# A change to a kernel

A Trainium2 kernel in raw Bass. Each change is traced through the code before it is run; then its result is given, and at the end why.

## The inputs

From the reference program:

~~~python
kernel_name = 'mk_conv_attn_hybrid_d2_conv_nchw128_r4_6133c3'
~~~

The reference program's inputs, by name, type and shape:

~~~text
x: float32 [16, 32, 56, 56]
L0_conv_w2: float32 [32, 32, 1, 3]
L0_conv_p6w: float32 [1, 32, 7, 1]
L0_conv_w7: float32 [32, 1, 1, 5]
L0_conv_w8: float32 [32, 1, 5, 5]
L0_conv_p9w: float32 [1, 1, 7, 32]
L1_attn_Wq: float32 [32, 32]
L1_attn_bq: float32 [32]
L1_attn_Wk: float32 [32, 32]
L1_attn_bk: float32 [32]
L1_attn_Wv: float32 [32, 32]
L1_attn_bv: float32 [32]
L1_ffn_router_w: float32 [32, 8]
L1_ffn_router_b: float32 [8]
L1_ffn_expert_w: float32 [8, 32, 32]
L1_ffn_expert_b: float32 [8, 32]
~~~

## The kernel

This version passes the check below. Parts that the changes do not touch are left out, as marked.

~~~python
import math
from contextlib import ExitStack
from typing import NamedTuple
import numpy as np
import concourse.bass as bass
from concourse import mybir
F32 = mybir.dt.float32
F16 = mybir.dt.float16
ALU = mybir.AluOpType
ACT = mybir.ActivationFunctionType
AX = mybir.AxisListType
N, C, H, W = 16, 32, 56, 56
P = 128
G = P // C
NG = N // G
T = H * W
TILE = 448
NT = T // TILE
TR = TILE // W
NC = -(-T // P)
LAST = T - (NC - 1) * P
NP = NC // 2
E = 8
GN_EPS, LN_EPS = 1e-5, 1e-5
XW, XTOP, XLEFT = W + 6, 4, 6
XLEN = (H + 2 * XTOP) * XW + 12
XS_LEN = XLEN - 2 * (G - 1)
YW, YTOP, YLEFT = W + 4, 3, 2
YLEN = (H + 2 * YTOP) * YW + 8
YS_LEN = (H + YTOP) * YW + 4
GR = 2 * XW
ORDER_0, ORDER = 15, 55
ORDER_F = 29
class Places(NamedTuple):
    TK: object
    XH: object
    Y16: object
    US: object
    SQ: object
    KS: object
def newton_rsqrt(link, eng, r, v, t):
    link(eng.tensor_tensor(t, r, r, ALU.mult))
    link(eng.tensor_tensor(t, t, v, ALU.mult))
    link(eng.tensor_scalar(t, t, -0.5, 1.5, ALU.mult, ALU.add))
    return link(eng.tensor_tensor(r, r, t, ALU.mult))
def build_program(nc, x, wts, out):
    def scratch(name, shape, dt):
        return nc.dram_tensor(name, shape, dt, kind="Internal").ap()
    scr = {
        "res": scratch("residual", (N, P, NC * C), F32),
        "val": scratch("values", (N, P, NC * C), F32),
        "ks": scratch("key_stacks", (N, P, T), F16),
        "us": scratch("query_stacks", (N, P, T), F16),
        "sums": scratch("sums", (N, P, T), F32),
        "tokens": scratch("tokens", (N, P, NC * C), F32),
        "ident": wts["ident"],
    }
    prepare(nc, x, wts, scr)
    attend(nc, scr)
    finish(nc, wts, scr, out)
def prepare(nc, x, wts, scr):
    with ExitStack() as ctx:
        def sb(name, shape, dt=F32):
            return ctx.enter_context(nc.sbuf_tensor("sb_" + name, shape, dt))
        def ps(name, shape, dt=F32):
            return ctx.enter_context(nc.psum_tensor(name, shape, dt))
        def sem(name):
            return ctx.enter_context(nc.semaphore(name))
        ident = sb("ident", [P, P])
        ident16 = sb("ident16", [P, P], F16)
# ... lines 71 to 88 left out
        TT = sb("TT", [P, 2, 4 * G, P])
        stacks = sb("stacks", [P, G * XS_LEN])
        XS = stacks[:].rearrange("p (n l) -> p n l", n=G)
        stacks2 = sb("stacks2", [P, G * YS_LEN])
        T2S = stacks2[:].rearrange("p (n l) -> p n l", n=G)
        XI = T2[:, 0:T]
        TM = stacks2[:, 0:G * NC * C]
        def token_places(tk, xh, yu, ks):
            return Places(tk, xh, yu.rearrange("p (k s c) -> p k s c", k=NC, s=G), yu[:, 0:T],
                          ks[:, 0:2 * NC * C].bitcast(F32).rearrange("p (k c) -> p k c", c=C), ks)
        TK, XH = sb("TK", [P, NC, C]), sb("XH", [P, NC, C])
        YU, KS = sb("YU", [P, NC * P], F16), sb("KS", [P, T], F16)
# ... lines 101 to 128 left out
        block = ctx.enter_context(nc.Block())
        x_g = x.rearrange("(g n) c h w -> g (n c) (h w)", n=G)
        tok_g = scr["tokens"].rearrange("(g n) p f -> g p n f", n=G)
        def image(name, r):
            return scr[name][bass.ds(r, 1)].rearrange("a p f -> (a p) f")
        NW = 14
        KSETS = 4
        TSETS = G * NT + NT
        HALVES = (range(0, 4), range(4, NT))
        def steps(eng, step):
            step(0, True, False, True)
            with eng.Fori(0, NG - 2) as i:
                step(i + 1, True, True, True)
            step(NG - 1, True, True, False)
            step(NG, False, True, False)
        def xrows(ap, row, col, rows=TR):
            a = row * XW + col
            return ap[..., a:a + rows * XW].rearrange("p (r w) -> p r w", w=XW)[:, :, 0:W]
        def yrows(ap, row, col, rows=TR):
            a = row * YW + col
            return ap[..., a:a + rows * YW].rearrange("p (r w) -> p r w", w=YW)[:, :, 0:W]
        @block.sync
        def _(sp):
            def load(g):
                sp.dma_start(XI, x_g[bass.ds(g, 1)].rearrange("a p t -> (a p) t")).then_inc(x_in, 16)
            load(0)
            for dst, name in ((ident, "ident"), (ident16, "ident16"), (eye4, "eye4"), (w8s, "w8s"), (w8e, "w8e"),
                              (w7e, "w7e")):
                sp.dma_start(dst[:], wts[name]).then_inc(w_in, 16)
            sp.dma_start(p6[:], wts["p6"]).then_inc(w_in, 16)
            sp.dma_start(p9[:].rearrange("p a c -> p (a c)"), wts["p9"]).then_inc(w_in, 16)
# ... lines 160 to 167 left out
            def load_tokens(r):
                sp.dma_start(TK[:].rearrange("p k c -> p (k c)"), image("tokens", r)).then_inc(tk_in, 16)
            def store(m, n, z=first, alone=False):
                r = m * G + n
                sp.wait_ge(res_ready, r + 1)
                sp.dma_start(image("res", r), z.TK.rearrange("p k c -> p (k c)")).then_inc(res_out, 16)
                sp.wait_ge(val_ready, r + 1)
                sp.dma_start(image("val", r), z.XH.rearrange("p k c -> p (k c)")).then_inc(val_out, 16)
                if n + 1 < G and not alone:
                    if n == 0:
                        sp.wait_ge(tok_out, m * 16 + 16)
                    sp.wait_ge(res_out, m * G * 16 + (n + 1) * 16)
                    load_tokens(r + 1)
                sp.wait_ge(ks_ready, m * G * KSETS + (n + 1) * KSETS)
                sp.dma_start(image("ks", r), z.KS).then_inc(ks_out, 16)
                sp.wait_ge(u_ready, m * G * NT + (n + 1) * NT)
                sp.dma_start(image("us", r), z.US).then_inc(us_out, 16)
            def step(g, new, old, more):
                m = g - 1
                if new:
                    sp.wait_ge(xp_ready, g + 1)
                    if old:
                        sp.wait_ge(conv5_full, g * NT)
                    for n in range(G):
                        for s in range(G):
                            sp.dma_start(XS[C * s:C * s + C, n, :],
                                         Xp[C * n:C * n + C, 2 * s:2 * s + XS_LEN]).then_inc(xs_in, 16)
                if old and not new:
                    for n in range(G):
                        store(m, n, own[n], True)
                    return
                if old:
                    store(m, 0)
                if new:
                    sp.wait_ge(t2_ready, g * NT + NT)
                    if old:
                        sp.wait_ge(tok_out, m * 16 + 16)
                    for n in range(G):
                        for s in range(G):
                            sp.dma_start(T2S[C * s:C * s + C, n, :],
                                         T2[C * n:C * n + C, YW * s:YW * s + YS_LEN]).then_inc(t2s_in, 16)
                if old:
                    store(m, 1)
                    store(m, 2)
                if more:
                    sp.wait_ge(taps_done, g + 1)
                    sp.wait_ge(t2s_in, g * 16 * G * G + 16 * G * G)
                    load(g + 1)
                if old:
                    store(m, 3)
# ... lines 218 to 296 left out
            def step(g, new, old, more):
                m = g - 1
                def keys_of(n):
                    return [(turn_keys, m, n, s) for s in range(KSETS)] if old else []
                def queries_of(n):
                    return [(queries, m, n, i) for i in range(NT)] if old else []
                def run(parts):
                    for part, *args in parts:
                        part(*args)
                if not new:
                    for n in range(G):
                        for s in range(KSETS):
                            turn_keys(m, n, s, own[n])
                        for i in range(NT):
                            queries(m, n, i, own[n])
                    return
                run(keys_of(0))
                run(queries_of(0))
                if new:
                    pe.wait_ge(xs_in, g * 16 * G * G + 16 * G * G)
                    for i in range(NT):
                        conv3(g, i)
                    between = {(0, 1): keys_of(1), (1, 0): queries_of(1)[0:4], (1, 1): queries_of(1)[4:7],
                               }
                    turn_stack(g, 0, 0)
                    turn_stack(g, 0, 1)
                    for n in range(G):
                        for h in range(2):
                            part = between.get((n, h), [])
                            inside = len(HALVES[h])
                            correlate(g, n, h, part[0:inside])
                            run(part[inside:])
                            if n + 1 < G:
                                turn_stack(g, n + 1, h)
                    for i in range(2):
                        pe.wait_ge(gram_out, g * 2 + i + 1)
                        nc.tensor.matmul(psT[:, i], adder[:], (gsb, gT)[i][:], start=True, stop=True).then_inc(gram_sum, 1)
                    pe.wait_ge(lhs10_ready, g + 1)
                    pe.wait_ge(t2s_in, g * 16 * G * G + 16 * G * G)
                    between = {0: keys_of(2), 1: queries_of(2), 4: keys_of(3), 5: queries_of(3)}
                    for i in range(NT):
                        conv5(g, i, between.get(i, ()))
                    turn_output(g)
# ... lines 340 to 345 left out
            def to_t2(g, i):
                act.wait_ge(conv3_full, g * NT + i + 1)
                nc.scalar.activation(yrows(T2[:], YTOP + TR * i, YLEFT),
                                     psA[:, i % 2, 0:TILE].rearrange("p (r w) -> p r w", w=W),
                                     ACT.Copy).then_inc(t2_ready, 1)
# ... lines 351 to 366 left out
            def high_parts(m, n, z=first):
                if n >= 1 and z is first:
                    act.wait_ge(us_out, m * G * 16 + n * 16)
                act.wait_ge(xh_ready, m * G + n + 1)
                for s in (0, 2):
                    nc.scalar.activation(z.Y16[:, :, s, :], z.XH, ACT.Copy).then_inc(y_high, 1)
            def keys(m, n, z=first):
                for s in range(KSETS):
                    a = 8 * s * P
                    w = min(8 * P, T - a)
                    act.wait_ge(k_full, (m * G + n) * KSETS + s + 1)
                    nc.scalar.activation(z.KS[:, a:a + w], psQ[:, s % 3].bitcast(F16)[:, 0:w], ACT.Copy).then_inc(ks_ready, 1)
            def query_high(m, n, tiles=range(NT), z=first):
                for i in tiles:
                    act.wait_ge(q_full, (m * G + n) * NT + i + 1)
                    nc.scalar.activation(z.US[:, i * TILE:(i + 1) * TILE], psQ[:, (KSETS + i) % 3, 0:TILE],
                                         ACT.Copy).then_inc(u_hi, 1)
# ... lines 384 to 464 left out
        def _(pool):
            def step(g, new, old, more):
                if old:
                    for n in range(G):
                        pool.wait_ge(xh_ready, (g - 1) * G + n + 1)
                        z = first if new else own[n]
                        nc.gpsimd.tensor_tensor(z.TK, z.TK, z.XH, ALU.add).then_inc(res_ready, 1)
            steps(pool, step)
        @block.vector
        def _(dve):
            done = [0]
            base = [0]
            def mark(ins):
                done[0] += 1
                return ins.then_inc(order, 1)
            def settled():
                dve.wait_ge(order, base[0] + done[0])
            def link(ins):
                mark(ins)
                settled()
# ... lines 485 to 524 left out
            def normalise(g):
                dve.wait_ge(stat_std, g + 1)
                link(nc.vector.reciprocal(rs[:], rs[:]))
                newton_rsqrt(link, nc.vector, rs[:], var[:], tmp1[:])
                nc.vector.tensor_scalar(xrows(Xp[:], XTOP, XLEFT, H), xi3, mv[:, 0:1], rs[:],
                                        ALU.subtract, ALU.mult).then_inc(xp_ready, 1)
            def taps5(rows):
                for i in rows:
                    link(nc.vector.scalar_tensor_tensor(out=x3, in0=xrows(Xp[:], 2 * i, 10, H), scalar=w8e[:, i:i + 1],
                                                        in1=x3, op0=ALU.mult, op1=ALU.add))
            def per_token(a):
                return a[:].unsqueeze(2).broadcast_to([P, NC, C])
# ... lines 537 to 564 left out
            def query_low(m, n, z=first):
                for i in range(NT):
                    dve.wait_ge(u_hi, (m * G + n) * NT + i + 1)
                    v = z.US[P // 2:P, i * TILE:(i + 1) * TILE]
                    nc.vector.tensor_tensor(v, psQ[P // 2:P, (KSETS + i) % 3, 0:TILE], v, ALU.subtract).then_inc(u_ready, 1)
            def taps_row(rows):
                for i in rows:
# ... lines 572 to 595 left out
                def add(tiles):
                    for i in tiles:
                        dve.wait_ge(conv5_full, g * NT + i + 1)
                        v = X1[:, i * TILE:(i + 1) * TILE]
                        nc.vector.tensor_tensor(v, psA[:, (NT + i) % 2, 0:TILE], v, ALU.add).then_inc(x1_ready, 1)
# ... lines 601 to 656 left out
                if old:
                    dve.wait_ge(val_out, m * G * 16 + G * 16)
                if more:
                    assert done[0] == (ORDER if old else ORDER_0), done[0]
            statistics(0)
            normalise(0)
            base[0] = done[0]
            FIRST = done[0] + ORDER_0
            steps(dve, step)
def attend(nc, scr):
    with ExitStack() as ctx:
        def sb(name, shape, dt=F32):
            return ctx.enter_context(nc.sbuf_tensor("at_" + name, shape, dt))
        def ps(name, shape, dt=F32):
            return ctx.enter_context(nc.psum_tensor("at_" + name, shape, dt))
        def sem(name):
            return ctx.enter_context(nc.semaphore("at_" + name))
        B = 3
        HALF = P // 2
        NF = NC - 1
        TF = NF * P
        QUADS = NF // G
        STEPS = NT * QUADS + 1
        SU = 2 * STEPS
        XPAIRS = 2 * STEPS
        AHEAD = 6
        PRS = 6
        LOADS = 6
        KS, US, UH = sb("KS", [P, B, T], F16), sb("US", [P, B, T], F16), sb("UH", [P, B, T], F16)
        V = sb("V", [P, B, NC, C])
        O = sb("O", [P, B, T])
        PR = sb("PR", [P, PRS, 2, TILE])
        PL = sb("PL", [P, 2, 4, TILE])
        XM = sb("XM", [P, NT, NF])
        XE = sb("XE", [P, 4])
# ... lines 692 to 694 left out
        ident = sb("ident", [P, P])
# ... lines 696 to 702 left out
        o_out = [sem(f"o_out{b}") for b in range(B)]
        block = ctx.enter_context(nc.Block())
        def first_place(m):
            return 0 if m == 0 else 2 * XPAIRS + (m - 1) * (2 * XPAIRS + 1)
        def place(m, pair):
            return first_place(m) + 2 * pair + (m >= 1 and pair >= 1)
        def turn_place(m):
            return first_place(m + 1) + (2 if m + 1 < N else 0)
        def half_tiles(bank):
            return 2 * bank, min(2 * bank + 1, NT - 1)
        def pairs_of(n, s):
            m, first = (n + 1, 2 * (s + AHEAD)) if s + AHEAD < STEPS else (n + 2, 2 * (s + AHEAD - STEPS))
            return [(m, first), (m, first + 1)] if m < N else []
        def turns(n, s):
            return s + AHEAD == STEPS and n + 1 < N
        @block.sync
        def _(sp):
            def load(n):
                b = n % B
                val = scr["val"][n]
                for dst, src in ((KS[:, b], scr["ks"][n]), (US[:, b], scr["us"][n]),
                                 (UH[HALF:P, b], scr["us"][n, 0:HALF]),
                                 (V[:, b, 0:NF].rearrange("p k c -> p (k c)"), val[:, 0:NF * C]),
                                 (V[0:HALF, b, NF], val[0:HALF, NF * C:NC * C]),
                                 (V[HALF:P, b, NF], val[0:HALF, NF * C:NC * C])):
                    sp.dma_start(dst, src).then_inc(k_in[b], 16)
            def max_rows(n):
                sp.wait_ge(mrow_ready, n + 1)
                for h in range(2):
                    row = US[C * (2 * h + 1):C * (2 * h + 1) + 1, n % B]
                    sp.dma_start(row[:, 0:TF].rearrange("a (k c) -> a k c", k=NF), mrow[1:NC, h]).then_inc(m_in, 16)
                    sp.dma_start(row[:, TF:T], mrow[0:1, h, 0:HALF]).then_inc(m_in, 16)
            def store(n):
                sp.wait_ge(o_ready, n * NT + NT)
                sp.dma_start(scr["sums"][n], O[:, n % B]).then_inc(o_out[n % B], 16)
            sp.dma_start(ident[:], scr["ident"]).then_inc(c_in, 16)
            for n in range(B):
                load(n)
            max_rows(0)
            for n in range(N):
                if n + 1 < N:
                    max_rows(n + 1)
                store(n)
                if n + B < N:
                    sp.wait_ge(v_full, (n + 1) * NT)
                    load(n + B)
            for b in range(B):
                sp.wait_ge(o_out[b], 16 * len(range(b, N, B)))
        @block.tensor
        def _(pe):
# ... lines 753 to 769 left out
            def maxima(m, pair):
                b, at = m % B, place(m, pair)
                if pair == 0:
                    pe.wait_ge(k_in[b], 16 * LOADS * (m // B + 1))
                if at + 1 >= 3:
                    pe.wait_ge(x_done, at - 1)
                for j in range(2):
                    u = (US, UH)[j][HALF * j:HALF * j + HALF, b]
                    k = KS[HALF * j:HALF * j + HALF, b]
                    o = psX[:, (at + j) % 3, 0:TILE]
                    if pair < 2:
                        for h, t in enumerate(half_tiles(2 * pair + j)):
                            last = nc.tensor.matmul(o[HALF * h:HALF * h + HALF], u[:, TF:T], k[:, t * TILE:(t + 1) * TILE],
                                                    start=True, stop=True)
                    else:
                        t, c = divmod(pair - 2, NF // 2)
                        c = 2 * c + j
                        last = nc.tensor.matmul(o, u[:, c * P:(c + 1) * P], k[:, t * TILE:(t + 1) * TILE],
                                                start=True, stop=True)
                    last.then_inc(x_full, 1)
            def turn_max(m):
                at = turn_place(m)
                pe.wait_ge(x_done, at - 2)
                pe.wait_ge(negm_ready, 2 * m + 2)
                nc.tensor.transpose(psX[0:NC, at % 3, 0:P], negm[:], ident[:]).then_inc(x_full, 1)
            def sums(n, q4):
                b, (t, k) = n % B, divmod(q4, QUADS)
                pe.wait_ge(p_ready, n * SU + 2 * q4 + 4)
                if k == 0 and n * NT + t >= 1:
                    pe.wait_ge(o_ready, n * NT + t)
                for q in range(G):
                    last = nc.tensor.matmul(psV[C * q:C * q + C, 0:TILE], V[:, b, G * k + q, :],
                                            PR[:, (2 * q4 + q // 2) % PRS, q % 2, :], start=(k == 0), stop=(k == QUADS - 1))
                last.then_inc(p_used, 1)
                if k == QUADS - 1:
                    a, w = HALF * (t % 2), TILE // G
                    for q in range(G):
                        last = nc.tensor.matmul(psV[C * q:C * q + C, q * w:(q + 1) * w], V[a:a + HALF, b, NF, :],
                                                PL[a:a + HALF, n % 2, t // 2, q * w:(q + 1) * w], start=False, stop=True,
                                                skip_group_check=True)
                    last.then_inc(v_full, 1)
            def ahead(n, s):
                pairs = pairs_of(n, s)
                if pairs:
                    maxima(*pairs[0])
                if turns(n, s):
                    turn_max(n + 1)
            def behind(n, s):
                pairs = pairs_of(n, s)
                if pairs:
                    maxima(*pairs[1])
# ... lines 821 to 840 left out
        def _(act):
            def exponentials(n, i):
                at = n * SU + i
                act.wait_ge(s_full, at + 1)
                if i < 2:
                    nc.scalar.activation(PL[:, n % 2, 2 * i:2 * i + 2], psS[:, i, :, 0:TILE], ACT.Exp).then_inc(p_ready, 1)
                else:
                    quad = n * (STEPS - 1) + (i - 2) // 2
                    if quad >= 3:
                        act.wait_ge(p_used, quad - 2)
                    nc.scalar.activation(PR[:, (i - 2) % PRS], psS[:, i % 2, :, 0:TILE], ACT.Exp).then_inc(p_ready, 1)
            def keep(n, t):
                b = n % B
                if t == 0 and n >= B:
                    act.wait_ge(o_out[b], 16 * (n // B))
                act.wait_ge(v_full, n * NT + t + 1)
                nc.scalar.activation(O[:, b, t * TILE:(t + 1) * TILE], psV[:, 0:TILE], ACT.Copy).then_inc(o_ready, 1)
            exponentials(0, 0)
            exponentials(0, 1)
            for n in range(N):
                for s in range(STEPS):
                    for i in (2 * s + 2, 2 * s + 3):
                        if i < SU:
                            exponentials(n, i)
                        elif n + 1 < N:
                            exponentials(n + 1, i - SU)
                    if s >= 1 and s % QUADS == 0:
                        keep(n, s // QUADS - 1)
        @block.vector
        def _(dve):
            def maxima(m, pair):
                at = place(m, pair)
                for j in range(2):
                    dve.wait_ge(x_full, at + j + 1)
                    if pair < 2:
                        o = XE[:, 2 * pair + j:2 * pair + j + 1]
                    else:
                        t, c = divmod(pair - 2, NF // 2)
                        o = XM[:, t, 2 * c + j:2 * c + j + 1]
                    nc.vector.tensor_reduce(o, psX[:, (at + j) % 3, 0:TILE], AX.X, ALU.max).then_inc(x_done, 1)
            def max_parts(m):
                dve.wait_ge(x_done, place(m, XPAIRS - 1) + 2)
                nc.vector.tensor_reduce(negm[:, 1:NC], XM[:].rearrange("p t c -> p c t"), AX.X, ALU.max,
                                        negate=True).then_inc(negm_ready, 1)
                nc.vector.tensor_reduce(negm[:, 0:1], XE[:], AX.X, ALU.max, negate=True).then_inc(negm_ready, 1)
            def max_halves(m):
                at = turn_place(m)
                dve.wait_ge(x_full, at + 1)
                nc.vector.tensor_copy(mt[:], psX[0:NC, at % 3, 0:P]).then_inc(x_done, 1)
                dve.wait_ge(x_done, at + 1)
                nc.vector.tensor_tensor(mt[0:1, 0:HALF], mt[0:1, 0:HALF], mt[0:1, HALF:P], ALU.min).then_inc(order, 1)
                if m >= 1:
                    dve.wait_ge(m_in, 64 * m)
                dve.wait_ge(order, 2 * m + 1)
                nc.vector.tensor_copy(mrow[:, 0, :], mt[:]).then_inc(order, 1)
                dve.wait_ge(order, 2 * m + 2)
                nc.vector.tensor_tensor(mrow[:, 1, :], mt[:], mrow[:, 0, :], ALU.subtract).then_inc(mrow_ready, 1)
            def step(n, s):
                pairs = pairs_of(n, s)
                if turns(n, s):
                    max_parts(n + 1)
                    dve.wait_ge(negm_ready, 2 * n + 4)
                if pairs:
                    maxima(*pairs[0])
                if turns(n, s):
                    max_halves(n + 1)
                if pairs:
                    maxima(*pairs[1])
            for pair in range(XPAIRS):
                maxima(0, pair)
            for s in range(STEPS - AHEAD, STEPS):
                step(-1, s)
            for n in range(N):
                for s in range(STEPS):
                    step(n, s)
def finish(nc, wts, scr, out):
    with ExitStack() as ctx:
        def sb(name, shape, dt=F32):
            return ctx.enter_context(nc.sbuf_tensor("fi_" + name, shape, dt))
        def ps(name, shape, dt=F32):
            return ctx.enter_context(nc.psum_tensor("fi_" + name, shape, dt))
        def sem(name):
            return ctx.enter_context(nc.semaphore("fi_" + name))
        TP = NC * P
        NU = NP + 1
        KSETS = 4
        QSETS = -(-NC // G)
        EC = E * C
        WZ = EC + E
        ident, ident16 = sb("ident", [P, P]), sb("ident16", [P, P], F16)
        wv, wv0 = sb("wv", [P, C + 1]), sb("wv0", [P, C + 1])
        wz, wz0 = sb("wz", [P, WZ]), sb("wz0", [P, WZ])
        wz16 = sb("wz16", [P, WZ], F16)
        rev = sb("rev", [P, E])
        SUMS = sb("SUMS", [P, 2, TP])
        RES = sb("RES", [P, 2, NC, C])
        ZS = sb("ZS", [P, 2, TP], F16)
        WT = sb("WT", [P, 2, NC, E])
        OUT = sb("OUT", [P, 2, QSETS * P])
        T1 = sb("T1", [P, 4, NC, C])
        rl = sb("rl", [P, 2, NP + 1])
        XH, SQ = sb("XH", [P, NC, C]), sb("SQ", [P, NC, C])
        lsum, lvar, lrs, ltmp = (sb(n, [P, NC]) for n in ("lsum", "lvar", "lrs", "ltmp"))
        Z16 = sb("Z16", [P, NC, G, C], F16)
        LG, CAND, SEL1, SEL2 = (sb(n, [P, NC, E]) for n in ("LG", "CAND", "SEL1", "SEL2"))
        top1, top2, cmax, gap, g1, g2 = (sb(n, [P, NC]) for n in ("top1", "top2", "cmax", "gap", "g1", "g2"))
        WE = sb("WE", [P, QSETS, E, G, C])
        psO = ps("psO", [P, 2, 512])
        psK = ps("psK", [P, 2, 1024], F16)
        psE = ps("psE", [P, 2, 512])
        psB = ps("psB", [P, 2, 512])
        psL = psB[:, 1, 0:NC * E]
        names = ("w_in w_zero w_ready o_full o_done t1_ready t1_cen t1_sq t1_var t1_std xh_ready z_high z16_ready k_full zs_ready "
                 "l_full lg_ready gap_ready gap_exp gates_ready e_full we_ready half_folded folded set_done out_ready order")
        (w_in, w_zero, w_ready, o_full, o_done, t1_ready, t1_cen, t1_sq, t1_var, t1_std, xh_ready, z_high, z16_ready, k_full, zs_ready,
         l_full, lg_ready, gap_ready, gap_exp, gates_ready, e_full, we_ready, half_folded, folded, set_done, out_ready,
         order) = map(sem, names.split())
        sums_in, res_in, out_done = ([sem(f"{s}{b}") for b in range(2)] for s in ("sums_in", "res_in", "out_done"))
        block = ctx.enter_context(nc.Block())
        NW = 3 + 6 * G
        STORES = 16 * (G + 1)
        FREE_OUT = 16
        FIRST, TURN = 3, 4
        assert N % TURN == 0
        def steps(eng, step):
            for n in range(FIRST):
                step(n, n % TURN, n // 2)
            with eng.Fori(0, (N - TURN) // TURN) as i:
                for n in range(FIRST, FIRST + TURN):
                    step(i * TURN + n, n % TURN, i * 2 + n // 2)
            for n in range(N - 1, N + 1):
                step(n, n % TURN, n // 2)
        def beyond(n, k):
            return not isinstance(n, int) or n > k
        def load_weights(eng, dst, dst0, w, b, n):
            for s in range(G):
                eng.dma_start(dst[C * s + 1:C * s + C, 0:n], wts[w][1:C, :]).then_inc(w_in, 16)
                eng.dma_start(dst[C * s:C * s + 1, 0:n], wts[b]).then_inc(w_in, 16)
                eng.dma_start(dst0[C * s + 1:C * s + C, 0:n], wts[w][0:1, :].broadcast_to([C - 1, n])).then_inc(w_in, 16)
        @block.sync
        def _(sp):
            def load(n, b):
                if beyond(n, 1):
                    sp.wait_ge(o_full, n * 2 - 2)
                sp.dma_start(SUMS[:, b, 0:T], scr["sums"][bass.ds(n, 1)].rearrange(
                    "a p t -> (a p) t")).then_inc(sums_in[b], 16)
                if beyond(n, 1):
                    sp.wait_ge(t1_ready, n - 1)
                sp.dma_start(RES[:, b].rearrange("p k c -> p (k c)"), scr["res"][bass.ds(n, 1)].rearrange(
                    "a p f -> (a p) f")).then_inc(res_in[b], 16)
            def store(n, b):
                o = out[bass.ds(n, 1)].rearrange("a c h w -> (a c) (h w)")
                full = QSETS - 1
                sp.wait_ge(out_ready, n + 1)
                for q in range(G):
                    sp.dma_start(o[:, 0:full * G * P].rearrange("c (k q p) -> c k q p", q=G, p=P)[:, :, q],
                                 OUT[C * q:C * q + C, b, 0:full * P].rearrange("c (k p) -> c k p", p=P)).then_inc(
                                     out_done[b], 16)
                sp.dma_start(o[:, full * G * P:T], OUT[0:C, b, full * P:full * P + LAST]).then_inc(out_done[b], 16)
            def step(n, c, r):
                b = c % 2
                if not isinstance(n, int) or n + 1 < N:
                    load(n + 1, 1 - b)
                if beyond(n, 1):
                    store(n - 2, b)
            sp.dma_start(ident[:], wts["ident"]).then_inc(w_in, 16)
            sp.dma_start(ident16[:], wts["ident16"]).then_inc(w_in, 16)
            sp.dma_start(rev[:], wts["rev"]).then_inc(w_in, 16)
            load(0, 0)
            sp.wait_ge(w_zero, 1)
            load_weights(sp, wv, wv0, "Wv", "bv", C)
            steps(sp, step)
            store(N - 1, 1)
            for b in range(2):
                sp.wait_ge(out_done[b], STORES * (N // 2) + FREE_OUT)
        @block.tensor
        def _(pe):
            def project(n, b, r, halves):
                for h in halves:
                    if h == 0:
                        pe.wait_ge(sums_in[b], (r + 1) * 16)
                    if beyond(n, 0):
                        pe.wait_ge(o_done, n * 2 + h - 1)
                    for q in range(NP + h):
                        a = (h * NP + q) * P
                        last = nc.tensor.matmul(psO[:, h, q * (C + 1):(q + 1) * (C + 1)], SUMS[:, b, a:a + P],
                                                wv[:], start=True, stop=True)
                    last.then_inc(o_full, 1)
            def turn_tokens(n, s):
                if beyond(n, 0) or s >= 2:
                    pe.wait_ge(zs_ready, n * KSETS + s - 1)
                for q in range(min(8, NC - 8 * s)):
                    last = nc.tensor.transpose(psK[:, s % 2, q * P:(q + 1) * P],
                                               Z16[:, 8 * s + q].rearrange("p s c -> p (s c)"), ident16[:])
                last.then_inc(k_full, 1)
            def router(n, b):
                pe.wait_ge(zs_ready, n * KSETS + KSETS)
                if beyond(n, 1):
                    pe.wait_ge(out_ready, n - 1)
# ... lines 1040 to 1043 left out
            def experts(n, b, units):
                for u in units:
                    if beyond(n, 0) or u >= 2:
                        pe.wait_ge(we_ready, n * NU + (u - 1 if u >= 2 else -u))
                    for j in range(2 if u < NP else 1):
                        a = (2 * u + j) * P
                        last = nc.tensor.matmul(psE[:, u % 2, j * EC:(j + 1) * EC], ZS[:, b, a:a + P], wz16[:, 0:EC],
                                                start=True, stop=True)
                    last.then_inc(e_full, 1)
            def sums(n, c):
                for s in range(QSETS):
                    pe.wait_ge(folded, n * QSETS + s + 1)
                    if s == 0 and beyond(n, 0):
                        pe.wait_ge(out_ready, n)
                    if s == 4 and (not isinstance(n, int) or n + 1 < N):
                        pe.wait_ge(lg_ready, n + 2)
                    w = min(G, NC - G * s) * C
                    for e in range(E // 4 + 1):
                        v = (WE[:, s, e] if e < E // 4 else T1[:, c, G * s:G * s + w // C]).rearrange("p q c -> p (q c)")
                        last = nc.tensor.matmul(psB[0:w, s // 4, s % 4 * P:(s % 4 + 1) * P], v[:, 0:w], ident[:],
                                                start=(e == 0), stop=(e == E // 4))
                    last.then_inc(set_done, 1)
            def step(n, c, r):
                b = c % 2
                m, mb, mc = n - 1, 1 - b, (c - 1) % TURN
                old = beyond(n, 0)
                new = not isinstance(n, int) or n < N
                more = not isinstance(n, int) or n + 1 < N
                if more:
                    project(n + 1, mb, r + b, (0,))
                if old:
                    experts(m, mb, (2, 3, 4))
                if more:
                    project(n + 1, mb, r + b, (1,))
                if old:
                    experts(m, mb, (5, 6))
                if new:
                    pe.wait_ge(z16_ready, n + 1)
                    pe.wait_ge(z_high, n * 2 + 2)
                for s in range(KSETS):
                    if new:
                        turn_tokens(n, s)
                    if old:
                        experts(m, mb, (s + 7,))
                if new:
                    router(n, b)
                if old:
                    experts(m, mb, (11, 12))
                if new:
                    experts(n, b, (0, 1))
                if old:
                    sums(m, mc)
            pe.wait_ge(w_ready, 1)
            project(0, 0, 0, (0, 1))
            steps(pe, step)
        @block.scalar
        def _(act):
            act.wait_ge(w_zero, 1)
            load_weights(act, wz, wz0, "wz", "bz", WZ)
            def to_image(n, b, r):
                act.wait_ge(set_done, n * QSETS + QSETS)
                if beyond(n, 1):
                    act.wait_ge(out_done[b], r * STORES + FREE_OUT)
                nc.scalar.activation(OUT[:, b, 0:4 * P], psB[:, 0], ACT.Copy)
                nc.scalar.activation(OUT[:, b, 4 * P:6 * P], psB[:, 1, 0:2 * P], ACT.Copy)
                nc.scalar.activation(OUT[0:C, b, 6 * P:7 * P], psB[0:C, 1, 2 * P:3 * P], ACT.Copy).then_inc(out_ready, 1)
            def step(n, c, r):
                b = c % 2
                if not isinstance(n, int) or n < N:
                    act.wait_ge(t1_cen, n + 1)
                    nc.scalar.activation(SQ[:], XH[:], ACT.Square).then_inc(t1_sq, 1)
                    act.wait_ge(t1_var, n + 1)
                    nc.scalar.activation(lrs[:], lvar[:], ACT.Sqrt).then_inc(t1_std, 1)
                if beyond(n, 1):
                    to_image(n - 2, b, r - 1)
                if not isinstance(n, int) or n < N:
                    act.wait_ge(xh_ready, n + 1)
                    if beyond(n, 0):
                        act.wait_ge(k_full, n * KSETS)
                    for s in (0, 2):
                        nc.scalar.activation(Z16[:, :, s, :], XH[:], ACT.Copy).then_inc(z_high, 1)
                    for s in range(KSETS):
                        a = 8 * s * P
                        w = min(8 * P, TP - a)
                        act.wait_ge(k_full, n * KSETS + s + 1)
                        if s == 0 and beyond(n, 1):
                            act.wait_ge(e_full, n * NU - NU)
                        nc.scalar.activation(ZS[:, b, a:a + w], psK[:, s % 2, 0:w], ACT.Copy).then_inc(zs_ready, 1)
                    act.wait_ge(l_full, n + 1)
                    nc.scalar.activation(LG[:].rearrange("p k e -> p (k e)"), psL, ACT.Copy).then_inc(lg_ready, 1)
                    act.wait_ge(gap_ready, n + 1)
                    nc.scalar.activation(g2[:], gap[:], ACT.Exp).then_inc(gap_exp, 1)
            steps(act, step)
            to_image(N - 1, 1, (N - 1) // 2)
        @block.gpsimd
        def _(pool):
            def fold(s, h):
                w = min(G, NC - G * s)
                return nc.gpsimd.tensor_tensor(WE[:, s, 0:h, 0:w], WE[:, s, 0:h, 0:w], WE[:, s, h:2 * h, 0:w], ALU.add)
            def residual(n, c, r):
                b = c % 2
                pool.wait_ge(o_done, n * 2 + 2)
                pool.wait_ge(res_in[b], (r + 1) * 16)
                nc.gpsimd.tensor_tensor(T1[:, c], T1[:, c], RES[:, b], ALU.add).then_inc(t1_ready, 1)
            def step(n, c, r):
                b = c % 2
                if beyond(n, 0):
                    for s in range(QSETS + 1):
                        if s < QSETS:
                            pool.wait_ge(we_ready, n * NU - NU + min(2 * s + 2, NU))
                            fold(s, E // 2).then_inc(half_folded, 1)
                        if s >= 1:
                            pool.wait_ge(half_folded, n * QSETS - QSETS + s)
                            fold(s - 1, E // 4).then_inc(folded, 1)
                if not isinstance(n, int) or n + 1 < N:
                    residual(n + 1, (c + 1) % TURN, r + b)
            residual(0, 0, 0)
            steps(pool, step)
        @block.vector
        def _(dve):
            done = [0]
            base = [0]
            def mark(ins):
                done[0] += 1
                return ins.then_inc(order, 1)
            def settled():
                dve.wait_ge(order, base[0] + done[0])
            def link(ins):
                mark(ins)
                settled()
            def per_token(a, n=C):
                return a.unsqueeze(2).broadcast_to([P, a.shape[1], n])
# ... lines 1176 to 1187 left out
            def o_part(h):
                q = NP + h
                return psO[:, h, 0:q * (C + 1)].rearrange("p (k c) -> p k c", c=C + 1), rl[:, h, 0:q]
            def invert(n, h):
                o, r = o_part(h)
                dve.wait_ge(o_full, n * 2 + h + 1)
                mark(nc.vector.reciprocal(r, o[:, :, C]))
            def divide(n, c, h):
                o, r = o_part(h)
                nc.vector.tensor_tensor(T1[:, c, h * NP:h * NP + NP + h, :], o[:, :, 0:C], per_token(r),
                                        ALU.mult).then_inc(o_done, 1)
            def step(n, c, r):
                b = c % 2
# ... lines 1201 to 1207 left out
                weigh(m, mb, (0,))
                dve.wait_ge(t1_ready, n + 1)
                mark(nc.vector.tensor_reduce(lsum[:], T1[:, c], AX.X, ALU.add))
                settled()
                mark(nc.vector.tensor_scalar(lsum[:], lsum[:], 1.0 / C, None, ALU.mult))
                weigh(m, mb, (1,))
                settled()
                nc.vector.tensor_tensor(XH[:], T1[:, c], per_token(lsum[:]), ALU.subtract).then_inc(t1_cen, 1)
                weigh(m, mb, (2,))
                dve.wait_ge(t1_sq, n + 1)
                link(nc.vector.tensor_reduce(lvar[:], SQ[:], AX.X, ALU.add))
                nc.vector.tensor_scalar(lvar[:], lvar[:], 1.0 / C, LN_EPS, ALU.mult, ALU.add).then_inc(t1_var, 1)
                weigh(m, mb, (3, 4))
                dve.wait_ge(t1_std, n + 1)
                link(nc.vector.reciprocal(lrs[:], lrs[:]))
                newton_rsqrt(link, nc.vector, lrs[:], lvar[:], ltmp[:])
                link(nc.vector.tensor_tensor(XH[:], XH[:], per_token(lrs[:]), ALU.mult))
                nc.vector.memset(XH[:, :, 0:1], 1.0).then_inc(xh_ready, 1)
                dve.wait_ge(z_high, n * 2 + 1)
                mark(nc.vector.tensor_tensor(Z16[:, :, 1, :], XH[:], Z16[:, :, 0, :], ALU.subtract))
                settled()
                nc.vector.tensor_copy(Z16[:, :, 3, :], Z16[:, :, 1, :]).then_inc(z16_ready, 1)
                weigh(m, mb, range(5, NU))
                dve.wait_ge(lg_ready, n + 1)
# ... lines 1232 to 1240 left out
                link(nc.vector.tensor_reduce(top2[:], LG[:], AX.X, ALU.max))
                nc.vector.tensor_tensor(gap[:], top2[:], top1[:], ALU.subtract).then_inc(gap_ready, 1)
                mark(nc.vector.tensor_tensor(CAND[:], LG[:], per_token(top2[:], E), ALU.is_equal))
                if nxt:
# ... lines 1245 to 1257 left out
                dve.wait_ge(gap_exp, n + 1)
                link(nc.vector.tensor_scalar(g1[:], g2[:], 1.0, None, ALU.add))
                link(nc.vector.reciprocal(g1[:], g1[:]))
                mark(nc.vector.tensor_tensor(g2[:], g2[:], g1[:], ALU.mult))
                mark(nc.vector.tensor_tensor(SEL1[:], SEL1[:], per_token(g1[:], E), ALU.mult))
                settled()
                link(nc.vector.tensor_tensor(SEL2[:], SEL2[:], per_token(g2[:], E), ALU.mult))
                link(nc.vector.tensor_tensor(WT[:, b], SEL1[:], SEL2[:], ALU.add))
                assert done[0] == (ORDER_F if nxt else ORDER_F - 2), done[0]
            for b, t in enumerate((wv, wv0)):
                nc.vector.memset(t[:], 0.0).then_inc(out_done[b], FREE_OUT)
            for t in (wz, wz0):
                nc.vector.memset(t[:], 0.0)
            nc.vector.memset(SUMS[:, :, T:TP], 1.0).then_inc(w_zero, 1)
            dve.wait_ge(w_zero, 1)
            dve.wait_ge(w_in, 16 * NW)
            link(nc.vector.tensor_tensor(wv[:], wv[:], wv0[:], ALU.subtract))
            link(nc.vector.tensor_tensor(wz[:], wz[:], wz0[:], ALU.subtract))
            for s in range(G):
                nc.vector.memset(wv[C * s:C * s + 1, C:C + 1], 1.0)
            link(nc.vector.tensor_copy(wz16[:], wz[:]))
            nc.vector.tensor_tensor(wz16[P // 2:P], wz[P // 2:P], wz16[P // 2:P], ALU.subtract).then_inc(w_ready, 1)
            for h in range(2):
                invert(0, h)
                settled()
                divide(0, 0, h)
            start = done[0]
            steps(dve, step)
def layouts(i):
    w8, w7 = i["L0_conv_w8"][:, 0], i["L0_conv_w7"][:, 0, 0]
    p6, p9 = i["L0_conv_p6w"][0, :, :, 0], i["L0_conv_p9w"][0, 0]
    right, left = slice(G - 1, 2 * G - 1), slice(0, G)
    return {
        "ident": np.eye(P, dtype=np.float32),
        "ident16": np.eye(P, dtype=np.float16),
        "eye4": np.tile(np.eye(C, dtype=np.float32), (G, 1)),
        "rev": np.tile(np.arange(E, 0, -1, dtype=np.float32), (P, 1)),
        "w8s": w8[:, :, 0:G].transpose(2, 0, 1).reshape(P, 5),
        "w8e": np.tile(w8[:, :, G], (G, 1)),
        "w7e": np.tile(w7, (G, 1)),
# ... lines 1298 to 1307 left out
def kernel(**inputs):
# ... lines 1309 to 1314 left out
    aps = {n: nc.dram_tensor(n, a.shape, mybir.dt.from_np(a.dtype), kind="ExternalInput").ap()
           for n, a in arrays.items()}
    out = nc.dram_tensor("out", (N, C, H, W), F32, kind="ExternalOutput").ap()
# ... lines 1318 to 1321 left out
~~~

## The check

Each version is built for the chip and then run in the instruction-level simulator with its race detector on. The run must end, and the outputs must be finite and agree with the reference within bounds. A version can fail by a data race, a semaphore race, a deadlock, NaN or inf, wrong values, a read of memory that it has not written, or a refusal by the build. The simulator fills memory that was never written with NaN and refuses most reads of bytes that still belong to an earlier tile.

## Change 1, to the kernel above

~~~diff
--- before.py
+++ after.py
@@ -31,6 +31,23 @@
 GR = 2 * XW
 ORDER_0, ORDER = 15, 55
 ORDER_F = 29
+class Ahead(NamedTuple):
+    ident: object
+    ident16: object
+    rev: object
+    wv: object
+    wv0: object
+    wz: object
+    wz0: object
+    wz16: object
+    SUMS: object
+    RES: object
+    w_in: object
+    w_zero: object
+    w_step: object
+    w_ready: object
+    sums_in: object
+    res_in: object
 class Places(NamedTuple):
     TK: object
     XH: object
@@ -56,8 +73,21 @@
         "ident": wts["ident"],
     }
     prepare(nc, x, wts, scr)
-    attend(nc, scr)
-    finish(nc, wts, scr, out)
+    with ExitStack() as ctx:
+        ahead = finish_tensors(nc, ctx)
+        attend(nc, wts, scr, ahead)
+        finish(nc, scr, out, ahead)
+WZ = E * C + E
+FI_LOADS = 3 + 6 * G
+def finish_tensors(nc, ctx):
+    def sb(name, shape, dt=F32):
+        return ctx.enter_context(nc.sbuf_tensor("fi_" + name, shape, dt))
+    def sem(name):
+        return ctx.enter_context(nc.semaphore("fi_" + name))
+    return Ahead(sb("ident", [P, P]), sb("ident16", [P, P], F16), sb("rev", [P, E]), sb("wv", [P, C + 1]),
+                 sb("wv0", [P, C + 1]), sb("wz", [P, WZ]), sb("wz0", [P, WZ]), sb("wz16", [P, WZ], F16),
+                 sb("SUMS", [P, 2, NC * P]), sb("RES", [P, 2, NC, C]), sem("w_in"), sem("w_zero"), sem("w_step"),
+                 sem("w_ready"), [sem(f"sums_in{b}") for b in range(2)], [sem(f"res_in{b}") for b in range(2)])
 def prepare(nc, x, wts, scr):
     with ExitStack() as ctx:
         def sb(name, shape, dt=F32):
@@ -663,7 +693,7 @@
             base[0] = done[0]
             FIRST = done[0] + ORDER_0
             steps(dve, step)
-def attend(nc, scr):
+def attend(nc, wts, scr, fin):
     with ExitStack() as ctx:
         def sb(name, shape, dt=F32):
             return ctx.enter_context(nc.sbuf_tensor("at_" + name, shape, dt))
@@ -735,11 +765,30 @@
             def store(n):
                 sp.wait_ge(o_ready, n * NT + NT)
                 sp.dma_start(scr["sums"][n], O[:, n % B]).then_inc(o_out[n % B], 16)
+            def finish_weights():
+                sp.wait_ge(fin.w_zero, 1)
+                sp.dma_start(fin.ident[:], wts["ident"]).then_inc(fin.w_in, 16)
+                sp.dma_start(fin.ident16[:], wts["ident16"]).then_inc(fin.w_in, 16)
+                sp.dma_start(fin.rev[:], wts["rev"]).then_inc(fin.w_in, 16)
+                for dst, dst0, w, b, n in ((fin.wv, fin.wv0, "Wv", "bv", C), (fin.wz, fin.wz0, "wz", "bz", WZ)):
+                    for s in range(G):
+                        sp.dma_start(dst[C * s + 1:C * s + C, 0:n], wts[w][1:C, :]).then_inc(fin.w_in, 16)
+                        sp.dma_start(dst[C * s:C * s + 1, 0:n], wts[b]).then_inc(fin.w_in, 16)
+                        sp.dma_start(dst0[C * s + 1:C * s + C, 0:n], wts[w][0:1, :].broadcast_to([C - 1, n])).then_inc(
+                            fin.w_in, 16)
+            def finish_images():
+                for n in range(2):
+                    sp.wait_ge(o_out[n], 16)
+                    sp.dma_start(fin.SUMS[:, n, 0:T], scr["sums"][n]).then_inc(fin.sums_in[n], 16)
+                    sp.dma_start(fin.RES[:, n].rearrange("p k c -> p (k c)"), scr["res"][n]).then_inc(fin.res_in[n], 16)
             sp.dma_start(ident[:], scr["ident"]).then_inc(c_in, 16)
             for n in range(B):
                 load(n)
             max_rows(0)
             for n in range(N):
+                if n == B:
+                    finish_weights()
+                    finish_images()
                 if n + 1 < N:
                     max_rows(n + 1)
                 store(n)
@@ -866,6 +915,23 @@
                             exponentials(n + 1, i - SU)
                     if s >= 1 and s % QUADS == 0:
                         keep(n, s // QUADS - 1)
+        @block.gpsimd
+        def _(pool):
+            for t in (fin.wv, fin.wv0, fin.wz, fin.wz0):
+                nc.gpsimd.memset(t[:], 0.0)
+            nc.gpsimd.memset(fin.SUMS[:, :, T:NC * P], 1.0).then_inc(fin.w_zero, 1)
+            pool.wait_ge(fin.w_zero, 1)
+            pool.wait_ge(fin.w_in, 16 * FI_LOADS)
+            nc.gpsimd.tensor_tensor(fin.wv[:], fin.wv[:], fin.wv0[:], ALU.subtract).then_inc(fin.w_step, 1)
+            nc.gpsimd.tensor_tensor(fin.wz[:], fin.wz[:], fin.wz0[:], ALU.subtract).then_inc(fin.w_step, 1)
+            pool.wait_ge(fin.w_step, 2)
+            for s in range(G):
+                nc.gpsimd.memset(fin.wv[C * s:C * s + 1, C:C + 1], 1.0).then_inc(fin.w_step, 1)
+            pool.wait_ge(fin.w_step, 2 + G)
+            nc.gpsimd.tensor_copy(fin.wz16[:], fin.wz[:]).then_inc(fin.w_step, 1)
+            pool.wait_ge(fin.w_step, 3 + G)
+            nc.gpsimd.tensor_tensor(fin.wz16[P // 2:P], fin.wz[P // 2:P], fin.wz16[P // 2:P],
+                                    ALU.subtract).then_inc(fin.w_ready, 1)
         @block.vector
         def _(dve):
             def maxima(m, pair):
@@ -913,7 +979,7 @@
             for n in range(N):
                 for s in range(STEPS):
                     step(n, s)
-def finish(nc, wts, scr, out):
+def finish(nc, scr, out, fin):
     with ExitStack() as ctx:
         def sb(name, shape, dt=F32):
             return ctx.enter_context(nc.sbuf_tensor("fi_" + name, shape, dt))
@@ -926,14 +992,8 @@
         KSETS = 4
         QSETS = -(-NC // G)
         EC = E * C
-        WZ = EC + E
-        ident, ident16 = sb("ident", [P, P]), sb("ident16", [P, P], F16)
-        wv, wv0 = sb("wv", [P, C + 1]), sb("wv0", [P, C + 1])
-        wz, wz0 = sb("wz", [P, WZ]), sb("wz0", [P, WZ])
-        wz16 = sb("wz16", [P, WZ], F16)
-        rev = sb("rev", [P, E])
-        SUMS = sb("SUMS", [P, 2, TP])
-        RES = sb("RES", [P, 2, NC, C])
+        ident, ident16, rev, wv, wz16, SUMS, RES = fin.ident, fin.ident16, fin.rev, fin.wv, fin.wz16, fin.SUMS, fin.RES
+        sums_in, res_in = fin.sums_in, fin.res_in
         ZS = sb("ZS", [P, 2, TP], F16)
         WT = sb("WT", [P, 2, NC, E])
         OUT = sb("OUT", [P, 2, QSETS * P])
@@ -950,14 +1010,13 @@
         psE = ps("psE", [P, 2, 512])
         psB = ps("psB", [P, 2, 512])
         psL = psB[:, 1, 0:NC * E]
-        names = ("w_in w_zero w_ready o_full o_done t1_ready t1_cen t1_sq t1_var t1_std xh_ready z_high z16_ready k_full zs_ready "
+        names = ("o_full o_done t1_ready t1_cen t1_sq t1_var t1_std xh_ready z_high z16_ready k_full zs_ready "
                  "l_full lg_ready gap_ready gap_exp gates_ready e_full we_ready half_folded folded set_done out_ready order")
-        (w_in, w_zero, w_ready, o_full, o_done, t1_ready, t1_cen, t1_sq, t1_var, t1_std, xh_ready, z_high, z16_ready, k_full, zs_ready,
+        (o_full, o_done, t1_ready, t1_cen, t1_sq, t1_var, t1_std, xh_ready, z_high, z16_ready, k_full, zs_ready,
          l_full, lg_ready, gap_ready, gap_exp, gates_ready, e_full, we_ready, half_folded, folded, set_done, out_ready,
          order) = map(sem, names.split())
-        sums_in, res_in, out_done = ([sem(f"{s}{b}") for b in range(2)] for s in ("sums_in", "res_in", "out_done"))
+        out_done = [sem(f"out_done{b}") for b in range(2)]
         block = ctx.enter_context(nc.Block())
-        NW = 3 + 6 * G
         STORES = 16 * (G + 1)
         FREE_OUT = 16
         FIRST, TURN = 3, 4
@@ -972,11 +1031,6 @@
                 step(n, n % TURN, n // 2)
         def beyond(n, k):
             return not isinstance(n, int) or n > k
-        def load_weights(eng, dst, dst0, w, b, n):
-            for s in range(G):
-                eng.dma_start(dst[C * s + 1:C * s + C, 0:n], wts[w][1:C, :]).then_inc(w_in, 16)
-                eng.dma_start(dst[C * s:C * s + 1, 0:n], wts[b]).then_inc(w_in, 16)
-                eng.dma_start(dst0[C * s + 1:C * s + C, 0:n], wts[w][0:1, :].broadcast_to([C - 1, n])).then_inc(w_in, 16)
         @block.sync
         def _(sp):
             def load(n, b):
@@ -999,16 +1053,10 @@
                 sp.dma_start(o[:, full * G * P:T], OUT[0:C, b, full * P:full * P + LAST]).then_inc(out_done[b], 16)
             def step(n, c, r):
                 b = c % 2
-                if not isinstance(n, int) or n + 1 < N:
+                if beyond(n, 0) and (not isinstance(n, int) or n + 1 < N):
                     load(n + 1, 1 - b)
                 if beyond(n, 1):
                     store(n - 2, b)
-            sp.dma_start(ident[:], wts["ident"]).then_inc(w_in, 16)
-            sp.dma_start(ident16[:], wts["ident16"]).then_inc(w_in, 16)
-            sp.dma_start(rev[:], wts["rev"]).then_inc(w_in, 16)
-            load(0, 0)
-            sp.wait_ge(w_zero, 1)
-            load_weights(sp, wv, wv0, "Wv", "bv", C)
             steps(sp, step)
             store(N - 1, 1)
             for b in range(2):
@@ -1093,13 +1141,11 @@
                     experts(n, b, (0, 1))
                 if old:
                     sums(m, mc)
-            pe.wait_ge(w_ready, 1)
+            pe.wait_ge(fin.w_ready, 1)
             project(0, 0, 0, (0, 1))
             steps(pe, step)
         @block.scalar
         def _(act):
-            act.wait_ge(w_zero, 1)
-            load_weights(act, wz, wz0, "wz", "bz", WZ)
             def to_image(n, b, r):
                 act.wait_ge(set_done, n * QSETS + QSETS)
                 if beyond(n, 1):
@@ -1264,19 +1310,8 @@
                 link(nc.vector.tensor_tensor(SEL2[:], SEL2[:], per_token(g2[:], E), ALU.mult))
                 link(nc.vector.tensor_tensor(WT[:, b], SEL1[:], SEL2[:], ALU.add))
                 assert done[0] == (ORDER_F if nxt else ORDER_F - 2), done[0]
-            for b, t in enumerate((wv, wv0)):
+            for b, t in enumerate((top1, top2)):
                 nc.vector.memset(t[:], 0.0).then_inc(out_done[b], FREE_OUT)
-            for t in (wz, wz0):
-                nc.vector.memset(t[:], 0.0)
-            nc.vector.memset(SUMS[:, :, T:TP], 1.0).then_inc(w_zero, 1)
-            dve.wait_ge(w_zero, 1)
-            dve.wait_ge(w_in, 16 * NW)
-            link(nc.vector.tensor_tensor(wv[:], wv[:], wv0[:], ALU.subtract))
-            link(nc.vector.tensor_tensor(wz[:], wz[:], wz0[:], ALU.subtract))
-            for s in range(G):
-                nc.vector.memset(wv[C * s:C * s + 1, C:C + 1], 1.0)
-            link(nc.vector.tensor_copy(wz16[:], wz[:]))
-            nc.vector.tensor_tensor(wz16[P // 2:P], wz[P // 2:P], wz16[P // 2:P], ALU.subtract).then_inc(w_ready, 1)
             for h in range(2):
                 invert(0, h)
                 settled()
~~~

### Trace

1. The diff, in order:
   - `Ahead` carries ten tensors, four semaphores, and the pairs `sums_in` and `res_in`.
   - `build_program` calls `finish_tensors` after `prepare` and keeps its context open over `attend` and `finish`.
   - `WZ` and `FI_LOADS` become module constants.
   - `attend` gets `finish_weights` and `finish_images` on sync, run at `n == B`, and a gpsimd block that prepares `wv`, `wz`, `wz16` and the ones tail of `SUMS`.
   - `finish` loses those allocations, the weight loads, `load(0, 0)`, the load of image 1 in step 0, and the DVE weight preparation. `out_done` is now pre-incremented by memsets of `top1` and `top2`.

2. Space in attend, bytes per partition. `KS`, `US`, `UH`: 3·3·3136·2 = 56448. `V` 9600, `O` 37632, `PR` 21504, `PL` 14336, `XM` and `XE` 688, `ident` 512. That is 140720, plus `negm`, `mt` and `mrow` (declared in left-out lines, about 1 KiB by their use). The new residents are 512 + 256 + 32 + 264 + 2112 + 528 + 25600 + 6400 = 35704. The total is near 178000 against about 212992 usable by the Trainium skill's SBUF page. `finish` keeps the same set as before, and `prepare` releases its tensors before `finish_tensors` runs. Space closes with more than 30 KiB left.

3. Weight load count. `finish_weights` issues 3 + 2·4·3 = 27 DMAs of 16, and `FI_LOADS` = 3 + 6·4 = 27. The wait `pool.wait_ge(fin.w_in, 16 * FI_LOADS)` is for 432, the full sum, so no partial mix of completions meets it.

4. Can a weight DMA collide with the Pool memsets? Only the last memset increments `w_zero`, while sync waits `fin.w_zero` ≥ 1. By the Trainium skill's GPSIMD page an instruction completes when all eight cores have finished, and each core goes to the next instruction only after its own share. The fifth memset complete therefore means the first four complete on every core. All sync writes to `wv`, `wv0`, `wz`, `wz0` follow that wait. Among the DMAs, rows `C*s` and `C*s+1:C*s+C` are disjoint.

5. The Pool chain. The two subtracts follow waits on `w_zero` and `w_in`, raising `w_step` to 1 and 2. The wait for 2 precedes the four memsets of `wv[C*s, C]`, which raise it to 6. The wait for `2 + G` = 6 precedes `tensor_copy` to `wz16`, which raises it to 7. The wait for `3 + G` = 7 precedes the last subtract, which gives `w_ready`. Every increment of `w_step` comes from Pool, and at each wait the threshold equals all that has been issued, so no later increment can meet it early. The GPSIMD warning about cores reading another core's partitions is satisfied as well.

6. Legality on Pool. All operands are SBUF. `wz16[P//2:P]` starts at partition 64 for all three operands; the single-row memsets start at 0, 32, 64 and 96. The last subtract mixes F32 and F16 inputs with an F16 output. The page says the ordinary elementwise path computes in fp32, so the residue is the same as from DVE; the rule that ties a cast to an issuer is for DMAs, and these DMAs do not change issuer rules. Whether Pool refuses mixed dtypes the Trainium skill does not say; it describes no such refusal, and this remains a small doubt.

7. Values. The memset gives zeros in `wv` column 32 and in rows `C*s` of `wv0`. After the subtract, row `C*s` holds the bias, the others the weight minus row 0, and then column 32 of row `C*s` becomes 1. That matches the removed DVE sequence. `fin.SUMS[:, :, T:NC * P]` covers columns 3136 to 3199, as before.

8. `finish_images` at n = 3. `store(0)`, `store(1)`, `store(2)` have been issued; `store(3)`, the next user of `o_out[0]`, comes after these waits on the same queue. `o_out[0]` ≥ 16 and `o_out[1]` ≥ 16 are thus each met only by the full completion of store 0 and store 1. The DMA page's warning about one DMA reading another's output is answered by these full waits. The reads of `scr["sums"][0]` and `[1]` are ordered.

9. Are `scr["res"][0]` and `[1]` in DRAM by then? They are written in `prepare`. On sync, `store(0, 0)` waits `res_out` ≥ 16 and `store(0, 1)` waits ≥ 32 before the following token loads. At those points only the DMAs counted have been issued on `res_out`. Both writes have landed, and the same queue later issues the early reads.

10. Deadlock? Sync waits `w_zero`, which Pool raises without needing anything. It waits for o_out of DMAs already issued, and those need nothing further. Pool waits for `w_in`, whose 27 DMAs sync issues without waiting for Pool again. `max_rows(4)` is only delayed. The cycle question closes.

11. Finish, first trips. `sums_in[0]` and `[1]` stand at 16 each from attend, or reach it later; the semaphores and tensors stay open in the outer context. Step 0 loads nothing. Step 1 runs `load(2, 0)`, waiting `o_full` ≥ 2 (both halves of `project(0)`), then `t1_ready` ≥ 1. `project(0)` waits `sums_in[0]` ≥ 16; `project(1)` waits `sums_in[1]` ≥ 16; `project(2)` has b = 0, r = 1 and waits 32. In the `Fori`, i = 0 and n = 3 loads image 4, after `o_full` ≥ 6. At n = 15, `n + 1 < N` fails, so image 15 is the last. The load that could lift `sums_in[b]` past a threshold is issued only after the matmuls behind that threshold, and `res_in` is held likewise by `t1_ready`.

12. Waits removed with blocks. DVE used to wait `w_in` itself before reading `rev`. Now Pool waits `w_in` inside attend's block, and finish's engines start after that block; attend already reuses prepare's SBUF, so a block end must order them. PE still waits `fin.w_ready` before reading `wv`, `wz16`, `ident`, `ident16` and the tail ones.

13. `out_done`. Two DVE memsets still give 16 to each. `top1` and `top2` have no other user before DVE writes them in step 0, after waits on PE, Pool and ScalarE. The stores' increments come after `out_ready`, which depends on DVE work behind the memsets, so thresholds `r * STORES + FREE_OUT` keep their meaning.

14. The `order` count. The preamble no longer marks the weight links, so before the steps only the two `invert` marks remain. `start = done[0]` records whatever was counted, and `settled()` inside the preamble uses `base[0]` = 0 with 1 then 2. How `step` uses `start` is in left-out lines; the printed assignment takes the new count itself.

15. Names. `ident`, `ident16`, `rev`, `wv`, `wz16`, `SUMS`, `RES`, `sums_in`, `res_in` are rebound from `fin`; `WZ` is global. `NW` and `w_in` lose their printed uses. Left-out lines of `router` and `weigh` cannot be checked for `wts`, but the printed uses of it are all removed.

16. Nothing found fails. The riskiest new access is the early read of `scr["sums"][n]` into `fin.SUMS`, closed by `sp.wait_ge(o_out[n], 16)` ahead of `store(3)`. The remaining doubt is the mixed-dtype subtract on Pool and the carry of semaphores across a block. The forecast is a pass.

Verdict before the run: it passes the check (chance of passing: 86 in 100).

### Result

The version passed the check. It also gave the right result on a Trainium2 chip.

## Why change 1 passed

A near version failed with a data race:

~~~text
RaceCondition: Serialization hazard (Pool instruction with Q7 core 0 writing SBUF partitions 32-47 then Pool instruction with Q7 core 2 writing SBUF partitions 32-47): the earlier instruction is Pool instruction #31 and engine Pool is only synchronized with Pool instructions through #29 when the current instruction issues; two Q7 cores both reading, or both writing, the same 16 SBUF partitions at the same time can corrupt data and hang the Pool engine (seen on trn2 hardware). Make the Pool engine wait for the earlier instruction's completion before it issues the current one.
Earlier instruction:
[cut]
~~~

From that version to this one:

~~~diff
--- before.py
+++ after.py
@@ -927,7 +927,8 @@
             pool.wait_ge(fin.w_step, 2)
             for s in range(G):
-                nc.gpsimd.memset(fin.wv[C * s:C * s + 1, C:C + 1], 1.0)
+                nc.gpsimd.memset(fin.wv[C * s:C * s + 1, C:C + 1], 1.0).then_inc(fin.w_step, 1)
+            pool.wait_ge(fin.w_step, 2 + G)
             nc.gpsimd.tensor_copy(fin.wz16[:], fin.wz[:]).then_inc(fin.w_step, 1)
-            pool.wait_ge(fin.w_step, 3)
+            pool.wait_ge(fin.w_step, 3 + G)
             nc.gpsimd.tensor_tensor(fin.wz16[P // 2:P], fin.wz[P // 2:P], fin.wz16[P // 2:P],
                                     ALU.subtract).then_inc(fin.w_ready, 1)
~~~

The place most easily broken is the Pool chain in attend. Each `nc.gpsimd.memset(fin.wv[C * s:C * s + 1, C:C + 1], 1.0)` is a one-partition instruction starting at 0, 32, 64 or 96, and the Q7 cores are counted from the operand's start, so core 0 does all four. The next instruction, `tensor_copy` into `wz16`, starts at partition 0, so core 2 writes 32-47.

The tensors differ. The message's rule still applies: two cores writing the same 16 partitions at once can corrupt data and hang Pool. Program order does not hold the second core back.

In the near version the memsets had no increment and no wait stood before the copy. Its message names core 0, then core 2, on 32-47, with Pool synchronised only through #29. Of the Pool instructions after the wait for 2, only the s = 1 memset writes partition 32 with core 0, and only the copy writes 32-47 with core 2, so the pair is the s = 1 memset (#31) against the copy.

The passing version adds `.then_inc(fin.w_step, 1)` to each memset and `pool.wait_ge(fin.w_step, 2 + G)`: two subtracts plus four memsets give exactly 6. `pool.wait_ge(fin.w_step, 3 + G)` does the same before the last subtract, whose start of 64 shifts the core map again. In the earlier kernel this work ran on `nc.vector`, which has no Q7 cores.

The trace in hindsight. The forecast was right. Step 5 decided it: it counted `w_step` to 6 and 7 and found a full wait before `tensor_copy` and before the last subtract. The only hazard between cores that it named was the stale read, and it never noted that the start partition moves the core map, or that writes to different tensors can clash. Step 16 named the early read of `scr["sums"][n]` as riskiest instead. The mixed-dtype subtract on Pool (steps 6 and 16) and the use of semaphores across the block (steps 12 and 16) are settled by the pass and the chip result. Step 12 inferred the block-end ordering from existing SBUF reuse. Steps 14 and 15 rested partly on left-out lines.

To carry over. When DVE work moves to Pool, check each pair of neighbouring instructions whose operands start at different partitions: map cores from each start, and require a completion wait where two cores touch the same 16 partitions, even in different tensors.
